# A change to a kernel

A Trainium2 kernel in raw Bass. Each change is traced through the code before it is run; then its result is given, and at the end why.

## The inputs

The reference program's inputs, by name, type and shape:

~~~text
L0_attn_x: float32 [4, 1024, 1024]
L0_attn_Wq: float32 [1024, 1024]
L0_attn_Wv: float32 [1024, 1024]
L0_attn_Wg: float32 [1024, 1024]
L0_attn_Wo: float32 [1024, 1024]
L0_attn_beta: float32 [16]
L0_attn_ln_g: float32 [1024]
L0_attn_ln_b: float32 [1024]
L0_ffn_router_w: float32 [64, 1024]
L0_ffn_w1: float32 [64, 384, 1024]
L0_ffn_v1: float32 [64, 384, 1024]
L0_ffn_w2: float32 [64, 384, 1024]
~~~

## The kernel

This version passes the check below. Parts that the changes do not touch are left out, as marked.

~~~python
from contextlib import ExitStack
import numpy as np
import concourse.bass as bass
from concourse import mybir
F32 = mybir.dt.float32
F32R = mybir.dt.float32r
I32 = mybir.dt.int32
ALU = mybir.AluOpType
ACT = mybir.ActivationFunctionType
AX_X = mybir.AxisListType.X
P = 128
TB = 512
NT = TB // P
SLOTS = 128
TOPK = 8
SEL = 64
# ... lines 17 to 21 left out
def build(nc, x, proj_w, ew, router, lam_in, g_in, b_in, out, batches, seq, experts):
    D = x.shape[1]
    KC = D // P
    FF = ew.shape[3] * 4 // (KC * 2)
    FC = FF // P
    NTOK = batches * seq
    NB = NTOK // TB
    assert seq == 2 * TB and KC == 8 and experts == (NB - 2) * EPB + EARLY + 1 and experts <= SEL
    PW = ew.shape[3]
    PK = KC // 4
    assert PW == PK * 2 * FF == FC * (D // 2)
    XW = D + SEL
    HT = 2 * TB * batches
# ... lines 35 to 37 left out
    with ctx:
        sem_of = {}
        def sem(name):
            sem_of[name] = ctx.enter_context(nc.semaphore(name))
            return sem_of[name]
        top = [0]
# ... lines 44 to 46 left out
        def place(name, shape, dt, at=None):
            size = int(np.prod(shape[1:])) * 4
            if at is None:
                at = top[0]
                top[0] += size
            assert at + size <= slab_bytes, (name, at, size)
            t = nc.alloc_sbuf_tensor_at(name, shape, dt, offset=slab_at + at, align_bytes=4)
            return t
        ident = place("ident", [P, P], F32)
# ... lines 56 to 59 left out
        keep = place("keep", [P, NB], F32)
        carry = place("carry", [P, KC], F32)
        start = place("start", [P, KC], F32)
        idx = place("idx", [P, SEL], I32)
        g_idx = place("g_idx", [P, 1], I32)
        s_idx = place("s_idx", [P, 1], I32)
        w_tab = place("w_tab", [P, SEL], F32)
        col = place("col", [P, 6, NT], F32)
        col_hi = place("col_hi", [P, 2, NT], F32R)
        half = place("half", [P, 4], F32)
        top[0] = -(-(top[0] + slab_at) // 128) * 128 - slab_at
        xT_hi = place("xT_hi", [P, KC, TB], F32R)
        xT_lo = place("xT_lo", [P, KC, TB], F32R)
        at_y = top[0]
        yb = place("yb", [P, KC, TB], F32)
        z_lo = place("z_lo", [P, KC, TB], F32R, at_y)
        at_g = top[0]
        gb = place("gb", [P, KC, TB], F32)
        z_hi = place("z_hi", [P, KC, TB], F32R, at_g)
# ... lines 79 to 86 stand in the diff
        tok6T = place("tok6T", [P, TB], F32R, at_st)
        sq = place("sq", [P, TB], F32)
        y_sum = place("y_sum", [P, TB], F32)
        q_sum = place("q_sum", [P, TB], F32)
        tok6 = place("tok6", [P, NT, P], F32)
        ln6T = place("ln6T", [P, KC, P], F32R)
        xn = place("xn", [P, KC, P], F32)
        at_o = top[0]
        ot = place("ot", [P, 4, TB], F32)
        xraw = place("xraw", [P, 2, KC, P], F32, at_o)
        at_e = top[0]
        ew_raw = place("ew_raw", [P, 3, PW], F32)
        ew_hi = place("ew_hi", [P, 3, PW], F32R)
        ew_lo = place("ew_lo", [P, 3, PW], F32R)
        xg = place("xg", [P, XW], F32)
        gT_hi = place("gT_hi", [P, KC, P], F32R)
        gT_lo = place("gT_lo", [P, KC, P], F32R)
        sh = place("sh", [P, FF], F32)
        hh = place("hh", [P, FF], F32)
        hT_hi = place("hT_hi", [P, FC, P], F32R)
        hT_lo = place("hT_lo", [P, FC, P], F32R)
        ys = place("ys", [P, D], F32)
        top[0] = at_e
        at_x = top[0]
        xt = place("xt", [P, 8, D], F32)
        pw3_hi = place("pw3_hi", [P, 2, KC, P], F32R, at_x)
        pw3_lo = place("pw3_lo", [P, 2, KC, P], F32R, at_x + 2 * KC * P * 4)
        keys = place("keys", [P, HT // 2], F32)
        key_base = place("key_base", [P, HT // 2], F32)
# ... lines 116 to 122 stand in the diff
        rep = place("rep", [P, NT, SEL], F32)
        mk = place("mk", [P, NT, 2 * SEL], F32)
        wt = place("wt", [P, 2, NT, SEL], F32)
        m8 = place("m8", [P, NT, 8], F32)
        bn = place("bn", [P, 2, NT, 2, 6], F32)
        mv = place("mv", [P, 2, NT, 2], F32)
        ve = place("ve", [P, 2, NT], F32)
        rs = place("rs", [P, 2, NT], F32)
        sm = place("sm", [P, 2, NT], F32)
        nmr = place("nmr", [P, 2, NT], F32)
        ln2 = place("ln2", [P, 2, KC], F32)
        ln2_hi = place("ln2_hi", [P, 2, KC], F32R)
        ln6 = place("ln6", [P, KC, P], F32)
        l1 = place("l1", [P, SLOTS], F32)
        l2 = place("l2", [SEL, 2 * SLOTS], F32)
        lf = place("lf", [SEL, SLOTS], F32)
        ka = place("ka", [P, SEL], I32)
        kb = place("kb", [P, SEL], I32)
        kc = place("kc", [P, SEL], I32)
        assert top[0] <= slab_bytes, top[0]
        psX = ctx.enter_context(nc.psum_tensor("psX", [P, 2, TB], F32))
        psH = ctx.enter_context(nc.psum_tensor("psH", [P, 2, TB], F32))
        psY = ctx.enter_context(nc.psum_tensor("psY", [P, 2, TB], F32))
        psA = ctx.enter_context(nc.psum_tensor("psA", [P, 2, TB], F32))
# ... lines 147 to 151 left out
        s_const = sem("s_const")
        s_vconst = sem("s_vconst")
        s_lam = sem("s_lam")
        s_rhi, s_rlo = sem("s_rhi"), sem("s_rlo")
        s_xld = [sem(f"s_xld{u}") for u in range(8)]
        s_xst = [sem(f"s_xst{u}") for u in range(8)]
        s_wst = sem("s_wst")
        s_spare = sem("s_spare")
        s_x0, s_x1 = sem("s_x0"), sem("s_x1")
        s_rw = sem("s_rw")
        s_clear = sem("s_clear")
        s_bn = sem("s_bn")
        s_nm = sem("s_nm")
        s_rs = sem("s_rs")
        s_xn = sem("s_xn")
        s_pT = sem("s_pT")
        s_praw = sem("s_praw")
# ... lines 169 to 174 stand in the diff
        s_tk = sem("s_tk")
        s_wm = sem("s_wm")
        s_mT = sem("s_mT")
        s_key = sem("s_key")
        s_ext = sem("s_ext")
        s_l2 = sem("s_l2")
        s_mrg = sem("s_mrg")
        s_lf = sem("s_lf")
        s_lfT = sem("s_lfT")
        s_ix = sem("s_ix")
        s_pw = [sem(f"s_pw{u}") for u in range(2)]
        s_pwhi, s_pwlo = sem("s_pwhi"), sem("s_pwlo")
        s_pj = sem("s_pj")
        s_vq = sem("s_vq")
        s_go = sem("s_go")
# ... lines 190 to 210 left out
        s_ew = [sem(f"s_ew{u}") for u in range(3)]
        s_ewhi, s_ewlo = sem("s_ewhi"), sem("s_ewlo")
        s_ewu = sem("s_ewu")
        s_gi = sem("s_gi")
        s_g = sem("s_g")
        s_w = sem("s_w")
        s_gT = sem("s_gT")
        s_ghi, s_glo = sem("s_ghi"), sem("s_glo")
        s_si = sem("s_si")
        s_hh = sem("s_hh")
        s_hT = sem("s_hT")
        s_hhi, s_hlo = sem("s_hhi"), sem("s_hlo")
        s_ys = sem("s_ys")
        s_sci = sem("s_sci")
        s_sc = sem("s_sc")
# ... lines 226 to 232 stand in the diff
        def half1(j, mm, a):
            return (NPJ // 2) * j + 2 * mm + a // 2
        def ng(j, m):
            return NPJ * j + 2 * KC + m
        def halfg(j, m):
            return (NPJ // 2) * j + KC + m // 2
        def n2(j, mm, w):
            return NPJ * j + 3 * KC + 2 * mm + w
        def half2(j, mm):
            return (NPJ // 2) * j + 3 * KC // 2 + mm
        def first_expert(j):
            return EPB * (j - 2) + EARLY
        def phases(eng, block):
            with eng.Fori(2, NB - 1) as j:
                block(j, first_expert(j), False)
            block(NB - 1, first_expert(NB - 1), True)
# ... lines 249 to 261 left out
        def out_room(mm):
            return ((pw3_hi, pw3_lo), (pw_hi, pw_lo), (pw2_hi, pw2_lo), (pw3_hi, pw3_lo))[mm]
        def bank_out(j, i):
            return psH if isinstance(j, int) and j == 0 and i % 2 == 1 else psA
        def bank_of(k):
            return psA if k == 2 else psY if k == 3 else psX if k % 2 == 0 or k >= NTILE - KC else psH
# ... lines 268 to 276 left out
        def _(sp):
# ... lines 278 to 284 left out
            def copy_x(i):
                sp.dma_start(out[bass.ds(i * P, P), :], x[bass.ds(i * P, P), :]
                             ).then_inc(s_x0 if i < NT else s_x1, 16)
# ... lines 288 to 292 left out
            def router_step(k):
# ... lines 294 to 297 left out
                if k + 1 < NTILE:
# ... lines 299 to 301 left out
                if 8 <= k + 7 < NTILE:
# ... lines 303 to 339 left out
            for p in range(2 * KC):
# ... lines 341 to 345 left out
                if 8 <= p < 8 + NT:
                    copy_x(p - 8)
            for m in range(KC):
                load_proj(0, 2 * KC + m + 4)
                router_step(NTILE - KC + m)
            router_step(NTILE)
            sp.dma_start(turned[NTILE, :, :], xt[:, 7, :]).then_inc(s_spare, 16)
            sp.dma_start(scratch[NTOK:NTOK + P, 0:D], xt[:, 7, :]).then_inc(s_spare, 16)
            sp.dma_start(scratch[NTOK:NTOK + P, D:XW], wt[:, 0, 0, :]).then_inc(s_spare, 16)
            for u in range(8):
                sp.wait_ge(s_xst[u], 16 * (NTILE // 8))
            for u in range(2):
                sp.wait_ge(s_tst[u], 16 * (NTILE - NT) // 2)
            load_xn(NT)
            copied = NT
            for mm in range(KC // 2):
                if mm == 1:
                    store_w(NB - 1)
                for w in range(2):
                    if mm < 2:
                        load_proj(0, 3 * KC + 2 * mm + w + 4)
                    elif mm == 2:
                        load_proj(0, NPJ + 2 + w)
                next_xn(0, mm)
# ... lines 370 to 388 stand in the diff
            for mm in range(KC // 2):
                for w in range(2):
                    if mm == 0:
                        load_proj(1, 3 * KC + w + 4)
                    elif mm == 2:
                        load_proj(1, NPJ + w)
                if mm == 0:
                    load_rest(0)
                next_xn(1, mm)
                if mm == 1:
                    for w in range(2):
                        load_proj(1, 3 * KC + w + 6)
                if mm > 0:
                    load_rest(mm)
                if mm == 3:
# ... lines 404 to 406 left out
            def run(j, e0, last):
# ... lines 408 to 416 left out
                for m in range(2, KC + 2):
# ... lines 418 to 422 left out
                    elif m == 5:
                        load_first(e0 + 6)
                    elif m == 7:
                        load_rest(e0 + 6, (0,))
                    elif m == 9:
# ... lines 428 to 454 left out
        def _(pool):
            pool.sem_inc(s_sum, 1)
            pool.memset(ident[:, :], 0.0).then_inc(s_const, 1)
            pool.wait_ge(s_const, 1)
            pool.affine_select(out=ident[:, :], in_=ident[:, :], compare_op=ALU.not_equal, fill=1.0, base=0,
                               pattern=[[-1, P]], channel_multiplier=1).then_inc(s_const, 1)
# ... lines 461 to 478 left out
            for h in range(2):
                pool.wait_ge(s_const, h + 2)
                pool.iota(key_iota[h * SEL:(h + 1) * SEL, :], pattern=[[-1, HT // 2]],
                          base=HT - h * (HT // 2), channel_multiplier=0).then_inc(s_const, 1)
            pool.wait_ge(s_const, 4)
# ... lines 484 to 497 left out
            def scatter(e, adds):
# ... lines 499 to 503 left out
                pool.indirect_dma_start(out, bass.IndirectOffsetOnAxis(ap=s_idx[:, 0:1], axis=0),
                                        ys[:, :], None, compute_op=ALU.add).then_inc(s_sc, 16)
            def add_sums(j, mm, h):
# ... lines 507 to 509 left out
                pool.tensor_tensor(y_sum[:, :], y_sum[:, :], yb[:, 2 * mm + h, :], ALU.add)
                pool.tensor_tensor(q_sum[:, :], q_sum[:, :], sq[:, :], ALU.add).then_inc(s_sum, 1)
# ... lines 512 to 527 left out
            def add_out(j, mm):
                wait_alone(pool, s_go, 16 * j + 8 + 2 * mm + 2 + 2)
                h, u = mm // 2, mm % 2
                pool.dma_start(out[bass.ds(j * TB + u * 2 * P, 2 * P), h * TB:(h + 1) * TB]
                               .rearrange("(t p) c -> p t c", p=P), ot[:, u * 2:u * 2 + 2, :],
                               accum_op=ALU.add).then_inc(s_acc, 16)
            clear_sums(0)
            for p in range(2 * KC):
# ... lines 536 to 541 left out
                elif p % 4 == 2:
# ... lines 543 to 545 left out
            inv_std(NB + 1)
# ... lines 547 to 562 left out
            for m in range(KC - 1):
                z_lo_of(1, m)
                if m == 4:
                    pool.wait_ge(s_ix, 5)
                    pool.wait_ge(s_wst, 16 * NTILE)
                    for u in range(8):
                        pool.wait_ge(s_xst[u], 16 * (NTILE // 8))
                    pool.wait_ge(s_spare, 48)
                    gather(0)
            pool.wait_ge(s_x1, 16 * (NTILE - NT))
# ... lines 573 to 607 left out
            scatter(experts - 1, 4 * NB)
            pool.wait_ge(s_sc, 16 * (experts + 1))
        @block.scalar
        def _(act):
            act.sem_inc(s_go, 2)
            def normalize(k):
                act.wait_ge(s_nm, group_of(k) + 1)
                c = slice(k % NT, k % NT + 1)
                act.activation(xt[:, k % 8, :], xt[:, k % 8, :], ACT.Identity, bias=nmr[:, k // NT % 2, c],
                               scale=rs[:, k // NT % 2, c]).then_inc(s_xn, 1)
            def turned_hi(k):
                act.wait_ge(s_pT, k + 1)
                dst = xT_hi[:, :, k * P:(k + 1) * P] if k < NT else rt_hi[:, k % 2, :, :]
                if k >= NT:
                    if k >= NT + 2:
                        wait_alone(act, s_tst[k % 2], 16 * ((k - NT) // 2))
                    act.activation(xraw[:, k % 2, :, :], chunks(bank_of(k)), ACT.Copy).then_inc(s_praw, 1)
                act.activation(dst, chunks(bank_of(k)), ACT.Copy).then_inc(s_phi, 1)
# ... lines 626 to 643 stand in the diff
                    act.wait_ge(s_pj, used)
                act.activation(dst[:, slot, :, :], pw_raw[:, slot, :, :], ACT.Copy).then_inc(s_pwhi, 1)
            def piece_hi(e, c, used=True):
                act.wait_ge(s_ew[c % 3], 16 * (2 * e + c // 3 + 1))
                if used:
                    act.wait_ge(s_ewu, PIECES * e + c - 2)
                act.activation(ew_hi[:, c % 3, :], ew_raw[:, c % 3, :], ACT.Copy).then_inc(s_ewhi, 1)
            def silu_h(e):
                act.wait_ge(s_ewu, PIECES * e + 4)
                act.activation(sh[:, :], psH[:, 0, 0:FF], ACT.Silu).then_inc(s_si, 1)
            def hT_hi_of(e):
                act.wait_ge(s_hT, e + 1)
                act.activation(hT_hi[:, :, :].rearrange("p f c -> p (f c)"), psX[:, 0, 0:FF],
                               ACT.Copy).then_inc(s_hhi, 1)
            def y_out(e, part=None):
                if part != 1:
                    act.wait_ge(s_w, e + 1)
                    wait_alone(act, s_sc, 16 * (e + 1))
                for h in range(2) if part is None else (part,):
                    wait_alone(act, s_ewu, PIECES * e + 5 + h)
                    o = act.activation(ys[:, h * TB:(h + 1) * TB], psY[:, h, :], ACT.Copy,
# ... lines 665 to 667 left out
            def gT_hi_of(e):
                wait_alone(act, s_g, 16 * (e + 1))
                act.activation(w_tab[:, bass.ds(e, 1)], xg[:, bass.ds(e + D, 1)], ACT.Copy).then_inc(s_w, 1)
                act.wait_ge(s_gT, e + 1)
                act.activation(gT_hi[:, :, :], chunks(psX), ACT.Copy).then_inc(s_ghi, 1)
# ... lines 673 to 683 left out
            def rows6(j):
                act.wait_ge(s_tT, j + 1)
                act.activation(tok6T[:, :], psH[:, 1, :], ACT.Copy).then_inc(s_t6, 1)
            def z_hi_of(j, m):
                act.wait_ge(s_z, KC * j + m + 1)
                act.activation(z_hi[:, m, :], yb[:, m, :], ACT.Copy).then_inc(s_zhi, 1)
            def out_copy(j, i):
                act.wait_ge(s_pj, n2(j, i, 1) + 1)
                wait_alone(act, s_acc, 16 * (4 * j + i + 1))
                for t in range(2):
                    s = i % 2 * 2 + t
                    act.activation(ot[:, s, :], bank_out(j, i)[:, t, :], ACT.Copy,
# ... lines 696 to 707 left out
            act.activation(r_hl[:, :, 0:SEL], r_raw[:, :, :], ACT.Copy).then_inc(s_rhi, 1)
# ... lines 709 to 711 left out
            for p in range(2 * KC):
# ... lines 713 to 717 left out
                elif p % 4 == 2:
# ... lines 719 to 721 left out
                if p == 1:
                    act.wait_ge(s_lnT, 1)
                    act.activation(ln6T[:, :, :], chunks(psX), ACT.Copy).then_inc(s_l6, 1)
            square(0, KC // 2 - 1, 1)
            for m in range(KC):
                if m < KC - 2:
                    proj_next(0, 2 * KC + m + 2)
                elif m == KC - 2:
                    for u in range(4):
                        act.wait_ge(s_xst[u], 16 * (NTILE // 8))
                    ahead(0, 3 * KC, pw3_hi)
                gate(0, m)
                if m == KC - 2:
                    ahead(0, 3 * KC + 1, pw3_hi)
                router_step(NTILE - KC + m)
                if m == 1:
                    rows6(0)
                if m == 2:
                    z_hi_of(0, 0)
                if m >= 2:
                    z_hi_of(0, m - 1)
            z_hi_of(0, KC - 1)
            def out_weights(mm):
# ... lines 745 to 751 stand in the diff
                act.wait_ge(s_xnl, 16 * (4 * j + mm + 1))
                act.activation(xT_hi[:, :, bass.ds(mm * P, P)], xn[:, :, :], ACT.Copy).then_inc(s_xhi, 1)
            for u in range(2):
                act.wait_ge(s_tst[u], 16 * (NTILE - NT) // 2)
            for mm in range(KC // 2):
                if mm == 0:
                    out_weights(1)
                elif mm == 1:
                    out_weights(2)
                elif mm == 2:
# ... lines 762 to 768 stand in the diff
                elif mm == 1:
                    out_weights(3)
                out_copy(0, mm)
            for mm in range(KC // 2):
                proj_next(1, 4 * mm + 2)
                proj_next(1, 4 * mm + 3)
                square(1, mm, 0)
                proj_next(1, 4 * mm + 4)
                proj_next(1, 4 * mm + 5)
                square(1, mm, 1)
            for m in range(KC):
                if m < KC - 2:
                    proj_next(1, 2 * KC + m + 2)
                elif m == KC - 2:
                    ahead(1, 3 * KC, pw2_hi)
                gate(1, m)
                if m == KC - 2:
                    ahead(1, 3 * KC + 1, pw2_hi)
# ... lines 787 to 803 left out
            def run_out(j, e, i, last):
# ... lines 805 to 810 left out
                if i == 1:
                    for w in range(2):
                        proj_hi(None, w, half2(j, 2), n2(j, 1, 0) + 1, pw2_hi)
# ... lines 814 to 829 left out
            def run(j, e0, last):
                def vq(mm):
                    e = e0 + mm
                    S = lambda a: proj_hi(None, a % 2, half1(j, mm, a), n1(j, mm, a) - 1)
# ... lines 834 to 880 left out
                proj_hi(None, 0, halfg(j, 8), None, pw2_hi)
                proj_hi(None, 1, halfg(j, 9), None, pw2_hi)
# ... lines 883 to 901 left out
        def _(dve):
            dve.sem_inc(s_vq, 2)
            dve.memset(half[:, :], -0.5).then_inc(s_vconst, 1)
            def stats_tile(k):
                dve.wait_ge(s_xld[k % 8], 16 * (k // 8 + 1))
                for i in range(2):
                    o = dve.bn_stats(bn[:, k // NT % 2, k % NT, i, :], xt[:, k % 8, i * TB:(i + 1) * TB])
                if k == tiles_of(group_of(k))[-1]:
                    o.then_inc(s_bn, 1)
            def stats_of(g):
                wait_alone(dve, s_bn, 3 * g + 1)
                h, c = tiles_of(g)[0] // NT % 2, slice(tiles_of(g)[0] % NT, tiles_of(g)[-1] % NT + 1)
                for k in tiles_of(g):
                    o = dve.bn_aggr(mv[:, h, k % NT, :], bn[:, h, k % NT, :, :].rearrange("p a b -> p (a b)"))
                o.then_inc(s_bn, 1)
                dve.wait_ge(s_bn, 3 * g + 2)
                dve.tensor_scalar(ve[:, h, c], mv[:, h, c, 1], EPS, None, ALU.add).then_inc(s_bn, 1)
            def shift_of(g):
                dve.wait_ge(s_rs, g + 1)
                h, c = tiles_of(g)[0] // NT % 2, slice(tiles_of(g)[0] % NT, tiles_of(g)[-1] % NT + 1)
                dve.scalar_tensor_tensor(nmr[:, h, c], mv[:, h, c, 0], -1.0, rs[:, h, c], ALU.mult,
                                         ALU.mult).then_inc(s_nm, 1)
            def low(k):
                dve.wait_ge(s_phi, k + 1)
                c = slice(k * P, (k + 1) * P)
                dst, hi = (xT_lo[:, :, c], xT_hi[:, :, c]) if k < NT else (rt_lo[:, k % 2, :, :],
# ... lines 928 to 968 stand in the diff
                wait_alone(dve, s_mT, b + 1)
                view = lambda t: t[:, :].rearrange("p (s b) -> p s b", b=batches)[:, :, b:b + 1]
                dve.scalar_tensor_tensor(view(keys), psY[:, 1, :].unsqueeze(2), float(HT), view(key_base),
                                         ALU.mult, ALU.add).then_inc(s_key, 1)
            def router_step(k):
                if k % NT == NT - 1 and k + 1 < NTILE:
                    shift_of(group_of(k + 1))
                low(k)
                if k + 5 < NTILE:
                    stats_tile(k + 5)
                if k % NT == 2 and k + 2 < NTILE:
                    stats_of(group_of(k + 2))
# ... lines 981 to 987 stand in the diff
            def eights(src, into, n, steps):
                c = slice(8 * n, 8 * n + 8)
                dve.max(into[:, c], src).then_inc(steps, 1)
                if n < SLOTS // 8 - 1:
                    dve.wait_ge(steps, 2 * n + 1)
                    dve.match_replace(src, into[:, c], src, -1.0).then_inc(steps, 1)
                    dve.wait_ge(steps, 2 * n + 2)
            def proj_lo(n, slot, dst=(pw_hi, pw_lo)):
                dve.wait_ge(s_pwhi, n + 1)
                dve.tensor_tensor(dst[1][:, slot, :, :], pw_raw[:, slot, :, :], dst[0][:, slot, :, :].bitcast(F32),
                                  ALU.subtract).then_inc(s_pwlo, 1)
            def piece_lo(e, c):
                dve.wait_ge(s_ewhi, PIECES * e + c + 1)
                dve.tensor_tensor(ew_lo[:, c % 3, :], ew_raw[:, c % 3, :], ew_hi[:, c % 3, :].bitcast(F32),
                                  ALU.subtract).then_inc(s_ewlo, 1)
# ... lines 1003 to 1018 left out
            def scan(j, mm, h):
# ... lines 1020 to 1022 left out
                dve.tensor_tensor_scan(st[:, :], lam[:, bass.ds(m, 1)].to_broadcast([P, TB]), psA[:, 0, :],
                                       start[:, bass.ds(m, 1)], ALU.mult, ALU.add).then_inc(s_vq, 1)
            def times_q(j, mm, h):
# ... lines 1026 to 1029 left out
                dve.tensor_copy(carry[:, bass.ds(m, 1)], st[:, TB - 1:TB]).then_inc(s_car, 1)
            def shift_in(j, m):
                dve.wait_ge(s_sh, KC * j + m + 1)
                ps = psH if isinstance(j, int) and j == 0 else psY
                dve.scalar_tensor_tensor(yb[:, m, :], yb[:, m, :], ln_g[:, m:m + 1], ps[:, m % 2, :],
                                         ALU.mult, ALU.add).then_inc(s_t, 1)
# ... lines 1036 to 1039 left out
            def token_var(j):
                own = lambda i: dve.wait_ge(s_col, CS * j + i)
# ... lines 1042 to 1044 left out
                own(1)
                dve.tensor_tensor(col[:, 2, :], col[:, 0, :], col[:, 0, :], ALU.mult).then_inc(s_col, 1)
                own(2)
                dve.tensor_tensor(col[:, 2, :], col[:, 1, :], col[:, 2, :], ALU.subtract).then_inc(s_col, 1)
                own(3)
                dve.tensor_scalar(col[:, 3, :], col[:, 2, :], 0.0, EPS, ALU.max, ALU.add).then_inc(s_col, 1)
            def token_six(j):
                own = lambda i: dve.wait_ge(s_col, CS * j + i)
                dve.wait_ge(s_rsy, j + 1)
                dve.tensor_tensor(col[:, 1, :], col[:, 3, :], col[:, 4, :], ALU.mult).then_inc(s_col, 1)
                own(5)
                dve.tensor_copy(col_hi[:, :, :], col[:, 0:2, :]).then_inc(s_col, 1)
                own(6)
# ... lines 1058 to 1071 left out
            def xT_lo_of(j, mm):
                dve.wait_ge(s_xhi, 4 * j + mm + 1)
                c = bass.ds(mm * P, P)
                dve.tensor_tensor(xT_lo[:, :, c], xn[:, :, :], xT_hi[:, :, c].bitcast(F32),
# ... lines 1076 to 1080 left out
                dve.tensor_copy(ln2[:, 1, :], ln_b[:, :]).then_inc(s_ln, 1)
                dve.wait_ge(s_ln, 1)
                dve.tensor_copy(ln2_hi[:, :, :], ln2[:, :, :]).then_inc(s_ln, 1)
                dve.wait_ge(s_ln, 2)
                six = ln6[:, :, 0:6].rearrange("p k (i r) -> p i k r", r=3)
                hi = ln2_hi[:, :, :].bitcast(F32)
                for r in (0, 2):
                    dve.tensor_copy(six[:, :, :, r], hi)
                dve.tensor_tensor(six[:, :, :, 1], ln2[:, :, :], hi, ALU.subtract).then_inc(s_ln, 1)
            stats_tile(0)
            stats_tile(1)
            stats_of(0)
            stats_tile(2)
            shift_of(0)
            stats_tile(3)
            stats_of(1)
# ... lines 1097 to 1102 stand in the diff
            o.then_inc(s_vconst, 1)
            stats_tile(4)
            proj_lo(0, 0)
            for k in range(NT):
                low(k)
            stats_tile(5)
            stats_of(2)
            proj_lo(1, 1)
            shift_of(2)
            dve.wait_ge(s_rhi, 1)
            dve.tensor_tensor(r_hl[:, :, SEL:2 * SEL], r_raw[:, :, :], r_hl[:, :, 0:SEL].bitcast(F32),
                              ALU.subtract).then_inc(s_rlo, 1)
            stats_tile(6)
            stats_tile(7)
            stats_of(3)
            dve.wait_ge(s_vconst, 2)
            starts(0)
            dve.wait_ge(s_lam, 1)
            for p in range(2 * KC):
# ... lines 1122 to 1135 left out
                if p == 2:
                    dve.wait_ge(s_const, 4)
                    dve.tensor_copy(key_base[:, :], key_iota[:, :]).then_inc(s_vconst, 1)
                    dve.wait_ge(s_vconst, 3)
            for m in range(KC):
                if m < KC - 2:
                    proj_lo(ng(0, m + 2), m % 2)
                elif m == KC - 2:
                    for w in range(2):
                        proj_lo(n2(0, 0, w), w, (pw3_hi, pw3_lo))
                if m == 0:
                    token_var(0)
                    router_step(NTILE - KC)
                    token_six(0)
                if m in (1, 2):
                    router_step(NTILE - KC + m)
# ... lines 1152 to 1161 left out
                if m == KC - 1:
                    gate_in(0, m)
                if m > 2:
                    router_step(NTILE - KC + m)
            lo_z7(0)
            def list8(r):
                eights(keys[:, :], l1, r, s_ext)
            def merge8(r):
                eights(l2[:, :], lf, r, s_mrg)
            done = 0
            for mm in range(KC // 2):
                if mm == 1:
                    dve.wait_ge(s_key, NB // 2 - 1)
                    keys_of(NB // 2 - 1)
                    dve.wait_ge(s_key, NB // 2)
                if mm in (0, 2):
# ... lines 1178 to 1184 stand in the diff
                    weights_of(NB - 1)
                elif mm == 1:
                    dve.wait_ge(s_pwlo, n2(0, 3, 0))
                    for w in range(2):
                        proj_lo(n2(0, 3, w), w, out_room(3))
                for r in range(ROUNDS_OUT[mm]):
                    list8(done + r)
                done += ROUNDS_OUT[mm]
            starts(1)
            for mm in range(KC // 2):
                scan(1, mm, 0)
                list8(done)
                times_q(1, mm, 0)
                dve.wait_ge(s_pwlo, n1(1, mm, 3))
                proj_lo(n1(1, mm, 3), 1)
# ... lines 1200 to 1207 left out
            assert done == SLOTS // 8
            dve.wait_ge(s_ext, LISTED)
            dve.tensor_copy(l2[:, 0:SLOTS], l1[0:SEL, :]).then_inc(s_lf, 1)
            done = 0
            for m in range(KC):
                if m < KC - 2:
                    proj_lo(ng(1, m + 2), m % 2)
                elif m == KC - 2:
                    for w in range(2):
                        proj_lo(n2(1, 0, w), w, (pw2_hi, pw2_lo))
# ... lines 1218 to 1221 left out
                if m == KC - 1:
                    own = lambda i: dve.wait_ge(s_ix, i)
                    dve.wait_ge(s_lfT, 1)
                    dve.tensor_scalar(ka[:, :], psX[:, 0, 0:SEL], -1.0, float(2 * HT), ALU.mult,
                                      ALU.add).then_inc(s_ix, 1)
                    own(1)
                    dve.tensor_scalar(kb[:, :], ka[:, :], batches - 1, seq.bit_length() - 1, ALU.bitwise_and,
                                      ALU.logical_shift_left).then_inc(s_ix, 1)
                    own(2)
                    dve.tensor_scalar(kc[:, :], ka[:, :], HT - 1, batches.bit_length() - 1, ALU.bitwise_and,
                                      ALU.logical_shift_right).then_inc(s_ix, 1)
                    own(3)
                    dve.tensor_tensor(idx[:, 0:experts], kb[:, 0:experts], kc[:, 0:experts],
                                      ALU.add).then_inc(s_ix, 2)
# ... lines 1236 to 1251 left out
            assert done == SLOTS // 8
# ... lines 1253 to 1261 left out
            def run_out(j, e, i, last):
# ... lines 1263 to 1268 left out
                if i == 1:
                    for w in range(2):
                        proj_lo(n2(j, 2, w), w, (pw2_hi, pw2_lo))
# ... lines 1272 to 1284 left out
            def run(j, e0, last):
                starts(j)
                def vq(mm):
                    e = e0 + mm
                    S = lambda a: proj_lo(n1(j, mm, a), a % 2)
# ... lines 1290 to 1338 left out
                for m in (8, 9):
                    proj_lo(ng(j, m), m % 2, (pw2_hi, pw2_lo))
# ... lines 1341 to 1355 left out
        @block.tensor
        def _(pe):
            def three(dst, l_hi, l_lo, r_hi_, r_lo_, first, last):
                pe.matmul(dst, l_hi, r_hi_, start=first, stop=False)
                pe.matmul(dst, l_hi, r_lo_, start=False, stop=False)
                return pe.matmul(dst, l_lo, r_hi_, start=False, stop=last)
            pe.wait_ge(s_const, 2)
            def turn_tile(k):
                pe.wait_ge(s_xn, k + 1)
                if k >= NTILE - KC:
                    pe.wait_ge(s_phi, k)
                    pe.wait_ge(s_plo, k - 1)
                elif k >= NT:
                    pe.wait_ge(s_plo, k - 1)
                for c in range(KC):
# ... lines 1371 to 1407 stand in the diff
                    masks_turn(k // (2 * NT) - 1)
            def proj(n, bank, slot, hi, lo, inside=()):
                pe.wait_ge(s_pwlo, n + 1)
                for k in range(KC):
                    if k == KC // 2:
                        for i in inside:
                            router_step(i)
                    o = three(psA[:, bank, :], pw_hi[:, slot, k, :], pw_lo[:, slot, k, :], hi[:, k, :],
                              lo[:, k, :], k == 0, k == KC - 1)
                o.then_inc(s_pj, 1)
            def vq_proj(j, mm, a, inside=()):
                pe.wait_ge(s_vq, 16 * j + 4 * mm + a + 1)
                if a < 2:
                    pe.wait_ge(s_go, 16 * j + a + 1)
                proj(n1(j, mm, a), a % 2, a % 2, xT_hi, xT_lo, inside)
            def g_proj(j, m):
# ... lines 1424 to 1427 left out
                proj(ng(j, m), m % 2, m % 2, xT_hi, xT_lo)
            def out_pass(j, h, u, pieces):
                for q in pieces:
                    if q == 0:
                        copies = max(2 * h + u - 1, 0) if isinstance(j, int) and j == 0 else 2 * h + u
                        pe.wait_ge(s_go, 16 * j + 8 + 2 * copies + 2)
                    if u == 0:
                        pe.wait_ge(s_zlo, (KC - 1) * j + min(2 * q + 2, KC - 1))
                        if q == 3:
                            pe.wait_ge(s_zlo7, j + 1)
                        pe.wait_ge(s_pwlo, NPJ * j + 3 * KC + 4 * h + q + 1)
                    if isinstance(j, int) and j == 0:
                        room = out_room(2 * h + q // 2)
                    else:
                        room = (pw2_hi, pw2_lo) if q < 2 else (pw_hi, pw_lo)
                    hi, lo = (t[:, q % 2, :, :].rearrange("p k c -> p (k c)") for t in room)
                    for kk in range(2):
                        k = 2 * q + kk
                        cols = slice(kk * TB, (kk + 1) * TB)
                        for t in range(2):
                            toks = slice((2 * u + t) * P, (2 * u + t + 1) * P)
                            o = three(bank_out(j, u)[:, t, :], z_hi[:, k, toks], z_lo[:, k, toks],
                                      hi[:, cols], lo[:, cols], k == 0, k == KC - 1)
                    if q % 2 == 1:
                        o.then_inc(s_pj, 1)
            def gather_turn(e):
                pe.wait_ge(s_g, 16 * (e + 1))
                for k in range(KC):
                    o = pe.transpose(psX[:, k // 4, (k % 4) * P:(k % 4 + 1) * P], xg[:, k * P:(k + 1) * P],
                                     ident[:, :])
# ... lines 1458 to 1470 left out
            def hidden_turn(e):
                pe.wait_ge(s_hh, e + 1)
                for f in range(FC):
                    o = pe.transpose(psX[:, 0, f * P:(f + 1) * P], hh[:, f * P:(f + 1) * P], ident[:, :])
                o.then_inc(s_hT, 1)
            def output_mm(e, halves=range(2)):
                for h in halves:
# ... lines 1478 to 1481 left out
                    for f in range(FC):
                        cols = slice(f * TB, (f + 1) * TB)
                        o = three(psY[:, h, :], hT_hi[:, f, :], hT_lo[:, f, :], ew_hi[:, c % 3, cols],
# ... lines 1485 to 1493 left out
            def token_turn(j):
                pe.wait_ge(s_col, CS * j + 7)
                for t in range(NT):
                    o = pe.transpose(psH[:, 1, t * P:(t + 1) * P], tok6[:, t, :], ident[:, :])
                o.then_inc(s_tT, 1)
            def shift(j, m):
                if m > 1:
                    pe.wait_ge(s_t, KC * j + m - 1)
                ps = psH if isinstance(j, int) and j == 0 else psY
# ... lines 1503 to 1507 left out
            for c in range(2):
                pe.wait_ge(s_plo, 3 + c)
                cols = slice(c * 2 * P, (c + 1) * 2 * P)
                for k in range(KC):
# ... lines 1512 to 1514 left out
                    o = three(psA[:, 0, cols], pw_hi[:, 0, k, :], pw_lo[:, 0, k, :], xT_hi[:, k, cols],
                              xT_lo[:, k, cols], k == 0, k == KC - 1)
            o.then_inc(s_pj, 1)
            for p in range(2 * KC):
# ... lines 1519 to 1524 left out
                if p == 1:
                    pe.wait_ge(s_ln, 3)
                    pe.wait_ge(s_plo, NT + 1)
                    for k in range(KC):
                        o = pe.transpose(psX[:, k // 4, (k % 4) * P:(k % 4 + 1) * P], ln6[:, k, :], ident[:, :])
                    o.then_inc(s_lnT, 1)
            for m in range(KC):
                g_proj(0, m)
                if m == 0:
                    pe.wait_ge(s_plo, NTILE - KC)
                    token_sums(0)
                elif m > 2:
                    shift(0, m - 1)
                router_step(NTILE - KC + m)
                if m == 1:
                    token_turn(0)
                elif m == 2:
                    pe.wait_ge(s_t6, 1)
                    shift(0, 0)
                    shift(0, 1)
            shift(0, KC - 1)
            for i in range(KC // 2):
                if i == 1:
                    masks_turn(NB // 2 - 1)
# ... lines 1549 to 1555 stand in the diff
                    vq_proj(1, mm, a)
            for m in range(KC):
                g_proj(1, m)
                if m == 0:
                    token_sums(1)
                elif m == 1:
                    token_turn(1)
                elif m == 2:
                    pe.wait_ge(s_t6, 2)
                    shift(1, 0)
                    shift(1, 1)
                else:
                    shift(1, m - 1)
                if m == KC - 2:
                    pe.wait_ge(s_mrg, LISTED)
                    pe.transpose(psX[:, 0, 0:SEL], lf[:, :], ident[0:SEL, 0:SEL]).then_inc(s_lfT, 1)
            shift(1, KC - 1)
            out_pass(1, 0, 0, range(3))
            pe.wait_ge(s_ix, 5)
            gather_turn(0)
            out_pass(1, 0, 0, (3,))
            hidden_mm(0)
            def run_out(j, e, h, u):
                out_pass(j, h, u, range(2))
                hidden_turn(e)
                out_pass(j, h, u, (2,))
                output_mm(e)
                gather_turn(e + 1)
                out_pass(j, h, u, (3,))
# ... lines 1585 to 1634 left out
            for j in range(2, NB):
# ... lines 1636 to 1638 left out
def kernel(L0_attn_x, L0_attn_Wq, L0_attn_Wv, L0_attn_Wg, L0_attn_Wo, L0_attn_beta, L0_attn_ln_g,
# ... lines 1640 to 1642 left out
    B, S, D = L0_attn_x.shape
    E, F, _ = L0_ffn_w1.shape
    K, H = D // P, L0_attn_beta.shape[0]
    NB = B * S // TB
# ... lines 1647 to 1655 left out
    router = np.zeros((P, K, SEL), np.float32)
# ... lines 1657 to 1670 left out
~~~

## The check

Each version is built for the chip and then run in the instruction-level simulator with its race detector on. The run must end, and the outputs must be finite and agree with the reference within bounds. A version can fail by a data race, a semaphore race, a deadlock, NaN or inf, wrong values, a read of memory that it has not written, or a refusal by the build. The simulator fills memory that was never written with NaN and refuses most reads of bytes that still belong to an earlier tile. The race detector takes semaphore waits and drains, with what follows from them, as order. Queue order serves between TensorE's matmuls and transposes, except in the row-tile case below; on another engine it does not order a compute instruction's write after an earlier compute instruction's read, whatever the distance. It also counts as data races, when nothing orders them, two engines on one PSUM bank and 32-partition quadrant, reads included; two matmuls from different row tiles of one tiling mode into one bank and quadrant; and two Pool instructions in which different Q7 cores both read or both write the same 16 partitions, the cores being counted from each operand's start partition. A wait on an engine's compute instruction covers its earlier compute instructions. Most reads of SBUF or PSUM bytes last written under another tensor's name are refused, padding included.

## Change 1, to the kernel above

~~~diff
--- before.py
+++ after.py
@@ -79,8 +79,8 @@
         pw_raw = place("pw_raw", [P, 2, KC, P], F32)
         pw_hi = place("pw_hi", [P, 2, KC, P], F32R)
         pw_lo = place("pw_lo", [P, 2, KC, P], F32R)
-        pw2_hi = place("pw2_hi", [P, 2, KC, P], F32R)
-        pw2_lo = place("pw2_lo", [P, 2, KC, P], F32R)
+        rt_both = place("rt_both", [P, 2, 2, KC, P], F32R)
+        pw2_hi, pw2_lo = rt_both[:, 0, :, :, :], rt_both[:, 1, :, :, :]
         rt_hi, rt_lo = pw2_hi, pw2_lo
         at_st = top[0]
         st = place("st", [P, TB], F32)
@@ -116,7 +116,8 @@
         key_iota = place("key_iota", [P, HT // 2], I32, top[0] - HT * 4)
         r_raw = place("r_raw", [P, KC, SEL], F32)
         r_hl = place("r_hl", [P, KC, 2 * SEL], F32R)
-        lg_lo = place("lg_lo", [P, 2, NT, SEL], F32)
+        s_sb = place("s_sb", [P, TB], F32)
+        fold = place("fold", [P, SEL], F32)
         lg = place("lg", [P, NT, SEL], F32)
         shf = place("shf", [P, NT, SEL], F32)
         ex = place("ex", [P, NT, SEL], F32)
@@ -169,6 +170,7 @@
         s_tst = [sem(f"s_tst{u}") for u in range(2)]
         s_phi, s_plo = sem("s_phi"), sem("s_plo")
         s_rt = sem("s_rt")
+        s_ls, s_lc = sem("s_ls"), sem("s_lc")
         s_lgl = sem("s_lgl")
         s_shf = sem("s_shf")
         s_ex = sem("s_ex")
@@ -226,7 +228,7 @@
         s_passed = sem("s_passed")
         N_PAR = 3
         NTILE = NTOK // P
-        TKS = 7
+        TKS = 6
         CS = 7
         def n1(j, mm, a):
             return NPJ * j + 4 * mm + a
@@ -370,19 +372,18 @@
                 if mm == 1:
                     for w in range(2):
                         load_proj(0, NPJ + w)
-                for i in range(2):
-                    copy_x(copied + 2 * mm + i)
-            copied += KC
             for mm in range(KC // 2):
                 for a in range(2, 6):
                     load_proj(1, 4 * mm + a + 2)
                     copy_x(copied + 5 * mm + a - 2)
                 copy_x(copied + 5 * mm + 4)
-            assert copied + 5 * KC // 2 == NTILE
+            copied += 5 * KC // 2
+            assert copied + KC == NTILE
             sp.wait_ge(s_ext, LISTED)
             sp.dma_start(l2[:, SLOTS:2 * SLOTS], l1[SEL:2 * SEL, :]).then_inc(s_l2, 16)
             for m in range(2, KC + 2):
                 load_proj(1, 2 * KC + m + 2)
+                copy_x(copied + m - 2)
                 if m == 4:
                     for c in range(3):
                         load_piece(0, c)
@@ -626,18 +627,30 @@
             def exp_of(q):
                 act.wait_ge(s_shf, q + 1)
                 act.activation(ex[:, :, :], shf[:, :, :], ACT.Exp).then_inc(s_ex, 1)
-            def logits_lo(q):
+            def logits_four():
+                act.wait_ge(s_ls, 1)
+                act.activation(s_sb[:, :], psY[:, 1, :], ACT.Copy).then_inc(s_lc, 1)
+            def logits_parts(k):
+                act.wait_ge(s_ls, k - NT + 2)
+                act.activation(s_sb[:, 0:2 * P], psY[:, 0, 2 * P:4 * P], ACT.Copy).then_inc(s_lc, 1)
+            def logits_out(q):
                 act.wait_ge(s_rt, q + 1)
-                act.activation(lg_lo[:, q % 2, :, :], psY[:, q % 2, :].rearrange("p (s e) -> p s e", e=2 * SEL)
-                               [:, :, SEL:2 * SEL], ACT.Copy).then_inc(s_lgl, 1)
+                if q > 0:
+                    act.wait_ge(s_tk, TKS * (q - 1) + 2)
+                act.activation(lg[:, :, :].rearrange("p s e -> p (s e)"), psY[:, 0, 0:NT * SEL],
+                               ACT.Copy).then_inc(s_lgl, 1)
             def router_step(k):
                 if k % NT == 2 and k > 2 * NT or k == NT + 3:
                     exp_of(k // NT - 1)
                 turned_hi(k)
                 if k + 1 < NTILE:
                     normalize(k + 1)
-                if k % NT == 1 and k > 2 * NT or k == NT + 2:
-                    logits_lo(k // NT - 1)
+                if k == NT:
+                    logits_four()
+                else:
+                    logits_parts(k - 1)
+                if k % NT == 1 and k > NT:
+                    logits_out(k // NT - 1)
             def proj_hi(n, slot, hf, used, dst=pw_hi):
                 act.wait_ge(s_pw[slot], 16 * (hf + 1))
                 if used is not None:
@@ -745,7 +758,7 @@
                 for w in range(2):
                     r = 3 * KC + 2 * mm + w
                     if mm == 2:
-                        act.wait_ge(s_rt, NB)
+                        act.wait_ge(s_ls, NTILE - NT + 1)
                     proj_hi(None, w, r // 2, ng(0, KC - 2 + w) + 1 if mm == 1 else None if mm == 2 else
                             n2(0, 1, 0) + 1, out_room(mm)[0])
             def take_xT(j, mm):
@@ -762,7 +775,8 @@
                     for w in range(2):
                         proj_hi(None, w, (NPJ + w) // 2, n2(0, 1, 1) + 1)
                 if mm == 0:
-                    logits_lo(NB - 1)
+                    logits_parts(NTILE - 1)
+                    logits_out(NB - 1)
                 take_xT(0, mm)
                 if mm == 0:
                     exp_of(NB - 1)
@@ -928,41 +942,37 @@
                                                                          rt_hi[:, k % 2, :, :])
                 raw = chunks(bank_of(k)) if k < NT else xraw[:, k % 2, :, :]
                 dve.tensor_tensor(dst, raw, hi.bitcast(F32), ALU.subtract).then_inc(s_plo, 1)
-            def take_logits(q):
-                dve.wait_ge(s_lgl, q + 1)
-                dve.tensor_tensor(lg[:, :, :], psY[:, q % 2, :].rearrange("p (s e) -> p s e", e=2 * SEL)
-                                  [:, :, 0:SEL], lg_lo[:, q % 2, :, :], ALU.add).then_inc(s_tk, 1)
             def top8_of(q):
                 E = experts
                 own = lambda i: dve.wait_ge(s_tk, TKS * q + i)
-                own(1)
+                dve.wait_ge(s_lgl, q + 1)
                 for s in range(NT):
                     o = dve.max(m8[:, s, :], lg[:, s, 0:E])
                 o.then_inc(s_tk, 1)
-                own(2)
+                own(1)
                 dve.tensor_tensor(shf[:, :, :], lg[:, :, :], m8[:, :, 0:1].to_broadcast([P, NT, SEL]),
                                   ALU.subtract).then_inc(s_shf, 1)
                 for s in range(NT):
                     o = dve.match_replace(rep[:, s, 0:E], m8[:, s, :], lg[:, s, 0:E], NEG)
                 o.then_inc(s_tk, 1)
-                own(3)
+                own(2)
                 dve.tensor_scalar(mk[:, :, q % 2 * SEL:q % 2 * SEL + E], rep[:, :, 0:E], NEG, None,
                                   ALU.is_equal).then_inc(s_tk, 1)
             def weights_of(q):
                 E = experts
                 own = lambda i: dve.wait_ge(s_tk, TKS * q + i)
-                own(4)
+                own(3)
                 dve.wait_ge(s_ex, q + 1)
                 w = wt[:, q % 2, :, 0:E]
                 if q >= 2:
                     wait_alone(dve, s_wst, 16 * NT * (q - 1))
                 dve.tensor_tensor(w, ex[:, :, 0:E], mk[:, :, q % 2 * SEL:q % 2 * SEL + E],
                                   ALU.mult).then_inc(s_tk, 1)
+                own(4)
+                dve.tensor_reduce(sm[:, 0, :], w, AX_X, ALU.add).then_inc(s_tk, 1)
                 own(5)
-                dve.tensor_reduce(sm[:, 0, :], w, AX_X, ALU.add).then_inc(s_tk, 1)
+                dve.reciprocal(sm[:, 1, :], sm[:, 0, :]).then_inc(s_tk, 1)
                 own(6)
-                dve.reciprocal(sm[:, 1, :], sm[:, 0, :]).then_inc(s_tk, 1)
-                own(7)
                 dve.tensor_tensor(w, w, sm[:, 1, :].unsqueeze(2).to_broadcast([P, NT, E]),
                                   ALU.mult).then_inc(s_wm, 1)
             def keys_of(b):
@@ -981,7 +991,6 @@
                 if k % (2 * NT) == NT and k > NT:
                     keys_of(k // (2 * NT) - 1)
                 if k % NT == 1 and k > 2 * NT or k == NT + 2:
-                    take_logits(k // NT - 1)
                     top8_of(k // NT - 1)
                 if k % NT == 3 and k > NT:
                     weights_of(k // NT - 1)
@@ -1097,6 +1106,8 @@
             dve.memset(carry[:, :], 0.0).then_inc(s_car, 1)
             dve.memset(idx[:, :], 0)
             dve.memset(ones[:, :], 1.0)
+            dve.wait_ge(s_const, 2)
+            dve.tensor_tensor(fold[:, :], ident[:, 0:SEL], ident[:, SEL:P], ALU.add)
             shift_of(1)
             for b in range(NB):
                 o = dve.memset(keep[:, b:b + 1], float(b % 2))
@@ -1178,7 +1189,6 @@
                     for w in range(2):
                         proj_lo(n2(0, mm + 1 if mm == 0 else 4, w), w, out_room(1))
                 if mm == 0:
-                    take_logits(NB - 1)
                     top8_of(NB - 1)
                 xT_lo_of(0, mm)
                 if mm == 0:
@@ -1371,37 +1381,52 @@
                     o = pe.transpose(bank_of(k)[:, c // 4, (c % 4) * P:(c % 4 + 1) * P],
                                      xt[:, k % 8, c * P:(c + 1) * P], ident[:, :])
                 o.then_inc(s_pT, 1)
-            def logits(k):
-                q, s = k // NT, k % NT
-                pe.wait_ge(s_plo, k + 1)
-                if k == 0:
-                    pe.wait_ge(s_rlo, 1)
-                if s == 0 and q >= 2:
-                    pe.wait_ge(s_tk, TKS * (q - 2) + 1)
-                    if q % 2 == 1:
-                        pe.wait_ge(s_key, q // 2)
+            def logits_first():
+                pe.wait_ge(s_plo, NT)
+                pe.wait_ge(s_rlo, 1)
                 for c in range(KC):
                     for i in range(2):
-                        t = (xT_hi, xT_lo)[i][:, c, k * P:(k + 1) * P] if k < NT else (rt_hi, rt_lo)[i][:, k % 2, c, :]
-                        o = pe.matmul(psY[:, q % 2, s * 2 * SEL:(s + 1) * 2 * SEL], t, r_hl[:, c, :],
+                        o = pe.matmul(psY[:, 1, :], r_hl[:, c, :], (xT_hi, xT_lo)[i][:, c, :],
                                       start=c == 0 and i == 0, stop=c == KC - 1 and i == 1)
+                o.then_inc(s_ls, 1)
+            def logits(k):
+                pe.wait_ge(s_plo, k + 1)
+                for c in range(KC):
+                    o = pe.matmul(psY[:, 0, 2 * P:4 * P].rearrange("p (a b) -> p a b", b=P), r_hl[:, c, :],
+                                  rt_both[:, :, k % 2, c, :], start=c == 0, stop=c == KC - 1)
+                o.then_inc(s_ls, 1)
+            def fold_first():
+                pe.wait_ge(s_lc, 1)
+                for s in range(NT):
+                    o = pe.matmul(psY[:, 0, s * SEL:(s + 1) * SEL], s_sb[:, s * P:(s + 1) * P], fold[:, :],
+                                  start=True, stop=True)
+                o.then_inc(s_rt, 1)
+            def fold_parts(k):
+                q, s = k // NT, k % NT
+                pe.wait_ge(s_lc, k - NT + 2)
+                if s == 0:
+                    pe.wait_ge(s_lgl, q)
+                for i in range(2):
+                    o = pe.matmul(psY[:, 0, s * SEL:(s + 1) * SEL], s_sb[:, i * P:(i + 1) * P], fold[:, :],
+                                  start=i == 0, stop=i == 1)
                 if s == NT - 1:
                     o.then_inc(s_rt, 1)
             def masks_turn(b):
-                pe.wait_ge(s_tk, TKS * (2 * b + 1) + 4)
+                pe.wait_ge(s_tk, TKS * (2 * b + 1) + 3)
+                if b > 0:
+                    pe.wait_ge(s_key, b)
                 for s in range(NT):
                     o = pe.transpose(psY[:, 1, s * P:(s + 1) * P], mk[:, s, :], ident[:, :])
                 o.then_inc(s_mT, 1)
             def router_step(k):
+                if k == NT + 1:
+                    fold_first()
+                elif k > NT + 1:
+                    fold_parts(k - 2)
                 if k < NTILE:
                     turn_tile(k)
                 if k == NT:
-                    logits(0)
-                    logits(1)
-                elif k == NT + 1:
-                    for i in range(2, NT):
-                        logits(i)
-                    logits(k - 1)
+                    logits_first()
                 else:
                     logits(k - 1)
                 if k % (2 * NT) == 3 and k > 2 * NT:
@@ -1549,7 +1574,10 @@
                 out_pass(0, i // 2, i % 2, range(2))
                 if i == 0:
                     router_step(NTILE)
-                out_pass(0, i // 2, i % 2, range(2, 4))
+                out_pass(0, i // 2, i % 2, (2,))
+                if i == 0:
+                    fold_parts(NTILE - 1)
+                out_pass(0, i // 2, i % 2, (3,))
             wait_alone(pe, s_xlo, 4)
             for mm in range(KC // 2):
                 for a in range(4):
~~~

### Trace

1. Hunks in order.
- `rt_both` [P,2,2,KC,P] replaces `pw2_hi`/`pw2_lo`, which become views.
- `lg_lo` (2048 B) goes; `s_sb` (2048 B) and `fold` (256 B) come.
- Semaphores `s_ls`, `s_lc` are added; `TKS` goes 7 to 6.
- SP: eight `copy_x` calls move later.
- ACT: `logits_four`, `logits_parts`, `logits_out` replace `logits_lo`. `out_weights(2)` waits on `s_ls`.
- DVE: `take_logits` goes, `s_tk` is renumbered, `fold` is built.
- PE: router weights become stationary. `psY[:,1]` holds the first four tiles, `psY[:,0,256:512]` the parts, `psY[:,0,0:256]` the folded logits.

2. Layout. `pw2_hi` and `pw2_lo` keep their combined bytes, and `at_st` does not move. All printed uses index four dimensions, then rearrange or bitcast, which a view allows. The moving operand `rt_both[:, :, k % 2, c, :]` is [128,2,128] with step 2048 elements. Partitions come from dim 0 alone, and the output is 256 fp32 in one bank. Dtypes are F32R with F32R; the fold is F32 with F32.

3. Overlay: do the 256 extra bytes push a list buffer under an early expert buffer? The new and old asserts both give NTILE = 4+20+8 = 32, so batches = 4 and HT = 4096. From `at_x`: xt 32768, keys and key_base to 49152, r_raw 51200, r_hl 55296, s_sb and fold to 57600. lg, shf, ex, rep end at 61696, mk 63744, wt 65792, small tiles and ln2 at 66624, ln6 70720, l1 71232, l2 72256, lf 72768, kc 73536. With FF = 512, ew_lo spans 49152 to 73728, so they still end inside the same alias. For a smaller FF, `xg` may cover lists, but `gather(0)` waits `s_ix` 5, after kc is read. With FF = 512 the expert overlay is larger than 73536, so the peak is not raised.

4. `fold` values: `ident[:,0:64]+ident[:,64:128]` has a one at p = e and p = e+64. `r_hl` has hi in columns 0:64 and lo in 64:128, so the fold sums both. DVE waits `s_const` 2, after `affine_select`. PE reads it after waits on later `s_plo` increments, which cover the DVE write. `s_sb` is filled by `logits_four` before `fold_first`.

5. First trips. PE step 4: `turn_tile(4)`, then `logits_first` waits `s_plo` 4 and `s_rlo` 1. Tile 3 was turned in psY; `low(3)` gives `s_plo` 4 and follows ACT's read through `s_phi`, so both readers are done. ACT step 4 waits `s_ls` 1, reads psY bank 1, gives `s_lc` 1. PE step 5: `fold_first` waits `s_lc` 1, writes bank 0, `s_rt` 1; `turn_tile(5)`; `logits(4)`, `s_ls` 2. ACT step 5: `logits_parts(4)` waits `s_ls` 2, so `fold_first` has finished with `s_sb`; `s_lc` 2; `logits_out(0)` waits `s_rt` 1, `s_lgl` 1. PE step 6: `fold_parts(4)` waits `s_lc` 2 and `s_lgl` 1 before touching bank 0. No overlap there.

6. Middle trip, k = 9. PE `fold_parts(7)` waits `s_lc` 5, given by `logits_parts(7)` in ACT step 8; `s_rt` 2; then `logits(8)` gives `s_ls` 6. ACT `logits_parts(8)` waits 6, then `logits_out(1)` reads bank 0. PE's next write there, `fold_parts(8)` at step 10, waits `s_lc` 6 and `s_lgl` 2. For other remainders the `s_lc` wait alone covers the single ACT read. Thus the PE/ACT bank 0 alternation is fully ordered, which matters since `PSUM_COLLISION` is per bank and quadrant in the Trainium skill's PSUM page.

7. Could `start=True` of `logits(k-1)` destroy folded logits in columns 0:256? That page says it clears only bits over the bank, not data. Every fold group is closed before the next group starts, and the second fold matmul follows its own first directly. Data survive.

8. `rt` slots: `turned_hi(k)` waits `s_pT` k+1, and PE issued `logits(k-2)` before `turn_tile(k)`; the wait covers it. The mid-projection groups are in psA, a different bank.

9. Numbering and the wait lost with `take_logits`. Per q: max 6q+1, match_replace +2, mk +3, product +4, sum +5, reciprocal +6. All `own` values and `masks_turn`'s +3 agree. The old `own(1)` ordered max's read of `lg` after `take_logits`' write of it. Now max waits `s_lgl` q+1, whose `logits_out(q)` waited `s_tk` 6(q-1)+2, the match_replace; the earlier `shf` subtract is covered too. `rep` is written after `own(1)` of the new q, which covers the earlier mk read. `shf` has `s_ex` from `weights_of(q-1)`. `lg` is protected by the same +2 wait.

10. psY bank 1: `masks_turn(b)` follows `logits_first`, whose ACT read `fold_first` awaited. For b = 1, 2, 3 `s_key` b closes DVE's read by `keys_of(b-1)`. The last, b = 3, runs at i = 1, with `keys_of(2)` done at step 28. mk for q = 2 is written at DVE step 13, after `keys_of(0)` at 12 waited `s_mT`.

11. Last trip. PE i = 0: `router_step(32)` runs `fold_parts(30)`, needing `s_lc` 28 from ACT step 31, then `logits(31)`, `s_ls` 29. ACT mm = 0: `logits_parts(31)` waits 29. PE runs piece 2, `fold_parts(31)` waits `s_lc` 29, `s_rt` 8. `logits_out(7)` then proceeds before `out_copy(0,0)`. Piece 2's `s_pwlo` comes from DVE `proj_lo`, before `top8_of(7)`. No cycle. `out_weights(2)` waits NTILE-NT+1 = 29, all reads of rt. Later writes to psY bank 0 follow PE's `s_xlo` 4, through `take_xT` after `logits_out`.

12. `copy_x`: 4..23 in the mm loop, 24..31 for m = 2..9, each once. Pool still waits `s_x1` for 28 copies. Does SP at m = 9 need Pool past that wait? `load_proj(1,27)` needs raw-slot reuse after `proj_lo(n2(1,0,1))` at DVE m = 6. The printed gates and shifts need only Pool work before its wait. Whether a partial `s_x1` wait exists in left-out lines cannot be settled.

13. No fault found. The riskiest access is the shared `psY[:,0]`, fold and parts against ACT reads; `fold_parts`'s waits on `s_lc` and `s_lgl` close it. The remaining risk is in unseen waits and build rules, so the forecast is a pass.

Verdict before the run: it passes the check (chance of passing: 82 in 100).

### Result

The version passed the check.

## Why change 1 passed

A near version read memory that it had not written, or went out of bounds:

~~~text
RuntimeError: Attempt to read data for sbuf tensor rt_both_75 (id: 33) accessed memory that's potentially conflicting with
  - pw2_hi_73 (line 53, 
~~~

From that version to this one:

~~~diff
--- before.py
+++ after.py
@@ -80,8 +80,7 @@
         pw_hi = place("pw_hi", [P, 2, KC, P], F32R)
         pw_lo = place("pw_lo", [P, 2, KC, P], F32R)
-        pw2_hi = place("pw2_hi", [P, 2, KC, P], F32R)
-        pw2_lo = place("pw2_lo", [P, 2, KC, P], F32R)
+        rt_both = place("rt_both", [P, 2, 2, KC, P], F32R)
+        pw2_hi, pw2_lo = rt_both[:, 0, :, :, :], rt_both[:, 1, :, :, :]
         rt_hi, rt_lo = pw2_hi, pw2_lo
-        rt_both = place("rt_both", [P, 2, 2, KC, P], F32R, top[0] - 4 * KC * P * 4)
         at_st = top[0]
         st = place("st", [P, TB], F32)
@@ -651,5 +650,5 @@
                 else:
                     logits_parts(k - 1)
-                if k % NT == 1 and k > 2 * NT or k == NT + 2:
+                if k % NT == 1 and k > NT:
                     logits_out(k // NT - 1)
             def proj_hi(n, slot, hf, used, dst=pw_hi):
~~~

The easiest place to break is the moving operand `rt_both[:, :, k % 2, c, :]`, which takes hi and lo in one matmul. ScalarE writes its bytes through `rt_hi` and VectorE through `rt_lo`. Here `pw2_hi, pw2_lo = rt_both[:, 0, :, :, :], rt_both[:, 1, :, :, :]` makes those names views, so writes and read belong to one tensor.

The near version placed `pw2_hi`, `pw2_lo` and then a third tensor `rt_both` over the same bytes. Its message names that pair: a read of `rt_both` conflicting with `pw2_hi`. The likely read is the first `logits(4)`. The rule, that most reads of bytes last written under another tensor's name are refused, comes from the check's text, and the message shows this read refused. The bytes themselves would have been the same.

The second differing line guards order. With `k == NT + 2`, `logits_out(0)` would follow `turned_hi(6)`, which needs `turn_tile(6)`. That sits behind `fold_parts(4)`, whose `pe.wait_ge(s_lgl, q)` needs `logits_out(0)`: a cycle by the code, not run. `if k % NT == 1 and k > NT` puts `logits_out(0)` in step 5, where ScalarE needs from TensorE only `turn_tile(5)`, `logits(4)` and `fold_first`.

On a chip. No chip run of this version is shown, and a pass in the simulator leaves that open.

The trace in hindsight. The forecast was right. Steps 5, 6 and 11 decided it: they follow `s_ls`, `s_lc`, `s_rt` and `s_lgl` through the first, middle and last trips, and the values recount (`s_lc` 5 and `s_ls` 6 in the middle, 28 and 29 at the end, `s_rt` 8). Step 2 accepted the views on layout and indexing but did not state the one-name rule, where the near version failed. Step 5 had `logits_out(0)` at the right step without asking what one step later would do. Step 3 rested on an assumed FF, and step 12 left a partial `s_x1` wait in unseen lines open; the pass settles both for the check.

To carry over. When one operand is to span two buffers written under their own names, check that those names are views of the tensor being read, not separate placements over the same bytes. When a consumer's step gains a wait on another engine, check that the increment does not come after something that engine needs from later in the same step.
